# A change to a kernel

A Trainium2 kernel in raw Bass. Each change is traced through the code before it is run; then its result is given, and at the end why.

## The inputs

From the reference program:

~~~python
kernel_name = 'mk_recurrent_d1_jaxref_r4_e9a0b2'
~~~

The reference program's inputs, by name, type and shape:

~~~text
L0_attn_x: float32 [4, 1024, 256]
L0_attn_W_in: float32 [8, 1024, 256]
L0_attn_conv_w: float32 [8, 512, 4]
L0_attn_conv_b: float32 [8, 512]
L0_attn_W_x: float32 [8, 48, 512]
L0_attn_W_dt: float32 [8, 512, 16]
L0_attn_b_dt: float32 [8, 512]
L0_attn_A_log: float32 [8, 512, 16]
L0_attn_D_par: float32 [8, 512]
L0_attn_W_out: float32 [8, 256, 512]
L0_ffn_Wr: float32 [256, 8]
L0_ffn_W1: float32 [8, 256, 1024]
L0_ffn_b1: float32 [8, 1024]
L0_ffn_W2: float32 [8, 1024, 256]
L0_ffn_b2: float32 [8, 256]
~~~

## The kernel

This version passes the check below. Parts that the changes do not touch are left out, as marked.

~~~python
from contextlib import ExitStack
import numpy as np
# ... lines 3 to 8 stand in the diff
P = 128
LAYERS, BATCH, SEQ, D = 8, 4, 1024, 256
INNER, STATES, TAPS, RANK = 512, 16, 4, 16
TOK = BATCH * SEQ
T = 512
TC = T // P
CB = INNER // P
DB = D // P
HALVES = SEQ // T
ITERS = LAYERS * BATCH
UPL = BATCH * HALVES
# ... lines 20 to 25 stand in the diff
ON_GPSIMD = [2, 5, 7, 10, 13]
ON_VECTOR = [n for n in range(STATES) if n not in ON_GPSIMD]
NV, NG = len(ON_VECTOR), len(ON_GPSIMD)
COL_A = 0
COL_W = COL_A + CB * STATES
COL_CB = COL_W + CB * TAPS
COL_DT = COL_CB + CB
# ... lines 33 to 36 left out
FRONT_BANKS = 3
assert FRONT % FRONT_BANKS == 0
FRONT_ACT, FRONT_VEC = FRONT - CB, CB
BACK = CB + DB
SCAN_0 = CB
DBU_0 = 2 * CB
HT_0 = 2 * TC
BACK_0 = BACK * UPL
def act_reads(U, item):
# ... lines 46 to 113 stand in the diff
        sem = lambda name: ctx.enter_context(nc.semaphore(name))
        w_in_sb = sb("w_in_sb", [P, DB, 2 * INNER])
        w_x_sb = sb("w_x_sb", [P, CB, RANK + 2 * STATES])
        w_dt_sb = sb("w_dt_sb", [RANK, INNER])
        w_out_sb = sb("w_out_sb", [P, CB, D])
        params = sb("params", [P, LAYERS, NPAR])
        cur = [sb(f"cur{h}", [P, NPAR]) for h in range(2)]
        u = [sb(f"u{h}", [P, CB, T]) for h in range(2)]
        zs = [sb(f"zs{h}", [P, CB, T]) for h in range(2)]
# ... lines 123 to 126 left out
        alive = sb("alive", [P, T])
# ... lines 128 to 145 left out
        ps_b = ctx.enter_context(nc.psum_tensor("ps_b", [P, 2, T], F32))
        ps_s = ctx.enter_context(nc.psum_tensor("ps_s", [P, 2, INNER], F32))
        ps_f = ctx.enter_context(nc.psum_tensor("ps_f", [P, FRONT_BANKS, 512], F32))
        ps_k = ctx.enter_context(nc.psum_tensor("ps_k", [P, 512], F32))
        par_in, par_set = sem("par_in"), sem("par_set")
        w_in_in, w_x_in, w_out_in = sem("w_in_in"), sem("w_x_in"), sem("w_out_in")
        front_ready, front_act, front_vec = sem("front_ready"), sem("front_act"), sem("front_vec")
        halo_set, xpad_set, conv_step, conv_done = sem("halo_set"), sem("xpad_set"), sem("conv_step"), sem("conv_done")
        th_set, u_done = sem("th_set"), sem("u_done")
        exp_done, log_done, soft_step = sem("exp_done"), sem("log_done"), sem("soft_step")
        delta_done = sem("delta_done")
        over_part = sem("over_part")
        over_set, over_counted, over_read, dead_set = sem("over_set"), sem("over_counted"), sem("over_read"), sem("dead_set")
        alive_set, alive_out, xm_set = sem("alive_set"), sem("alive_out"), sem("xm_set")
        par_exp, pool_waited = sem("par_exp"), sem("pool_waited")
        cur_set, duB_done, duB_turned, decay_done = sem("cur_set"), sem("duB_done"), sem("duB_turned"), sem("decay_done")
        scanned, state_turned, carried = sem("scanned"), sem("state_turned"), sem("carried")
        yv_added, prod_done, yg_added, y_done = sem("yv_added"), sem("prod_done"), sem("yg_added"), sem("y_done")
        back_ready, back_read, gated_done = sem("back_ready"), sem("back_read"), sem("gated_done")
        block = ctx.enter_context(nc.Block())
# ... lines 166 to 172 left out
        def _(sp):
            sp.dma_start(params[:], par).then_inc(par_in, 16)
            def store_alive(U, h, it):
                sp.wait_ge(alive_set, U + 1)
                sp.dma_start(alive_dram[:, bass.ds((it % BATCH) * SEQ + h * T, T)], alive[0:1, :]).then_inc(alive_out, 16)
            def load_in(layer):
                sp.dma_start(w_in_sb[:], w_in[:, :, bass.ds(layer * 2 * INNER, 2 * INNER)]).then_inc(w_in_in, 16)
            def load_x(layer):
                sp.dma_start(w_x_sb[:], w_x[:, :, bass.ds(layer * (RANK + 2 * STATES), RANK + 2 * STATES)]).then_inc(w_x_in, 16)
                sp.dma_start(w_dt_sb[:], w_dt[:, bass.ds(layer * INNER, INNER)]).then_inc(w_x_in, 16)
            def load_out(layer):
                sp.dma_start(w_out_sb[:], w_out[:, :, bass.ds(layer * D, D)]).then_inc(w_out_in, 16)
            def stores(layer):
                for b in range(BATCH):
                    for h in range(HALVES):
                        store_alive((layer * BATCH + b) * HALVES + h, h, b)
            load_in(0)
            load_x(0)
            load_out(0)
            with sp.Fori(1, LAYERS) as layer:
                stores(layer - 1)
                sp.wait_ge(front_ready, (layer * UPL - 1) * FRONT + Z_IN + CB)
                load_in(layer)
                sp.wait_ge(front_ready, (layer * UPL - 1) * FRONT + DT_IN + CB)
                load_x(layer)
                sp.wait_ge(back_ready, layer * UPL * BACK)
                load_out(layer)
            stores(LAYERS - 1)
            sp.wait_ge(alive_out, 16 * LAYERS * UPL)
        @block.gpsimd
        def _(pool):
            def wait_counted(semaphore, count):
                pool.wait_ge(semaphore, count)
                pool.sem_inc(pool_waited, 1)
            def unit(U, h, it, more):
                for n in range(STATES + 2):
                    if n < STATES:
                        for t in range(TC):
                            if n == 0:
                                wait_counted(front_act, act_reads(U, DU_T + t))
                            if t == 0:
                                wait_counted(duB_turned, U * STATES * CB + CB * n + CB)
                            nc.gpsimd.tensor_scalar(duB[n % 2][:, t, :], duT[:, t, :],
                                                    bc[h][:, t * 2 * STATES + n:t * 2 * STATES + n + 1], 1.0,
                                                    ALU.mult, ALU.mult).then_inc(duB_done, 1)
                    if n - 2 in ON_GPSIMD[1:]:
                        g = ON_GPSIMD.index(n - 2)
                        for t in range(TC):
                            pool.wait_ge(prod_done, U * TC * NG + TC * g + t + 1)
                            if g > 1:
                                pool.wait_ge(yg_added, U * TC * (NG - 1) + TC * (g - 2) + t + 1)
                            nc.gpsimd.tensor_tensor(yg[:, t, :], yg[:, t, :], prod[:, t % 2, :], ALU.add).then_inc(yg_added, 1)
            units(pool, unit)
        @block.scalar
        def _(act):
# ... lines 228 to 244 left out
            def relu_abs(U, h, j):
                bias = cur[h][:, COL_DT + j:COL_DT + j + 1]
# ... lines 247 to 291 left out
            def unit(U, h, it, more):
                for n in range(STATES + 1):
                    if n < STATES:
                        for j in range(CB):
# ... lines 296 to 299 left out
                            nc.scalar.activation(decay[:, j, :], delta[h][:, j, :], ACT.Exp,
                                                 scale=cur[h][:, a:a + 1]).then_inc(decay_done, 1)
# ... lines 302 to 502 left out
        def _(pe):
            def bank(U, item):
                before = item - FRONT_BANKS
# ... lines 506 to 512 left out
            def count_over(U, h):
                pe.wait_ge(over_set, U + 1)
                pe.wait_ge(back_read, BACK_0 + BACK * U - (BACK if h == 1 else 2 * BACK))
                for k in range(DB):
                    last = nc.tensor.matmul(ps_k[:], ones_mat[:], xm[:, k, :], start=(k == 0), stop=(k == DB - 1))
                last.then_inc(over_counted, 1)
            def in_proj(U, h, it, item):
# ... lines 520 to 523 left out
                for k in range(DB):
                    last = nc.tensor.matmul(out, w_in_sb[:, k, item * P:(item + 1) * P],
                                            xm[:, k, :], start=(k == 0), stop=(k == DB - 1))
                last.then_inc(front_ready, 1)
            def dt_raw_proj(U, h, it):
# ... lines 529 to 531 left out
                for k in range(CB):
                    last = nc.tensor.matmul(out[0:RANK, :], w_x_sb[:, k, 0:RANK], u[h][:, k, :],
                                            start=(k == 0), stop=(k == CB - 1))
                last.then_inc(front_ready, 1)
            def bc_proj(U, h):
                out = bank(U, BC_IN)
                for t in range(TC):
                    for k in range(CB):
                        last = nc.tensor.matmul(out[:, t * 2 * STATES:(t + 1) * 2 * STATES],
# ... lines 541 to 547 left out
            def turn_du(U, t):
                pe.wait_ge(delta_done, U + 2)
                out = bank(U, DU_T + t)
                for j in range(CB):
                    last = nc.tensor.transpose(out[:, j * P:(j + 1) * P], du[:, j, t * P:(t + 1) * P], ident[:])
# ... lines 553 to 568 left out
            def turn_duB(U, n, j):
# ... lines 570 to 572 left out
                for t in range(TC):
                    last = nc.tensor.transpose(ps_b[:, j % 2, t * P:(t + 1) * P], duB[n % 2][:, t, j * P:(j + 1) * P], ident[:])
                last.then_inc(duB_turned, 1)
            def turn_state(U, n, t):
# ... lines 577 to 585 left out
                for j in range(CB):
                    last = nc.tensor.transpose(ps_s[:, t % 2, j * P:(j + 1) * P], state[n % 2][:, j, t * P:(t + 1) * P], ident[:])
                last.then_inc(state_turned, 1)
            def turn_y(U, j, counts):
                pe.wait_ge(y_done, TC * U + 2 * TC)
                if j == 0:
                    pe.wait_ge(over_read, counts)
                pe.wait_ge(back_read, BACK_0 + BACK * U + j)
                for t in range(TC):
                    last = nc.tensor.transpose(ps_k[:, t * P:(t + 1) * P], yv[:, t, j * P:(j + 1) * P], ident[:])
                last.then_inc(back_ready, 1)
            def out_proj(U, it, k):
# ... lines 598 to 600 left out
                for j in range(CB):
                    last = nc.tensor.matmul(ps_k[:], w_out_sb[:, j, k * P:(k + 1) * P], gated[:, j, :],
                                            start=(j == 0), stop=(j == CB - 1))
                last.then_inc(back_ready, 1)
            def unit(U, h, it, more):
# ... lines 606 to 629 left out
                if h == 1:
                    for j in range(CB):
                        turn_y(U, j, U + 2 if more else U + 1)
                    for k in range(DB):
                        out_proj(U, it, k)
            pe.sem_inc(duB_turned, DBU_0)
            pe.sem_inc(state_turned, HT_0)
            count_over(0, 0)
            for n in range(STATES + 1):
# ... lines 639 to 696 stand in the diff
                sp.dma_start(xt[s % 2][:], x_v[s]).then_inc(x_in[s % 2], 16)
                if s:
                    sp.wait_ge(final, s)
                    sp.dma_start(out_v[s - 1], gate[(s - 1) % 2][:]).then_inc(stored[(s - 1) % 2], 16)
            sp.wait_ge(final, STEPS)
            sp.dma_start(out_v[STEPS - 1], gate[(STEPS - 1) % 2][:]).then_inc(stored[(STEPS - 1) % 2], 16)
            for i in range(2):
# ... lines 704 to 747 stand in the diff
                    for k in range(DB):
                        c = (i % 2) * D + k * P
                        last = nc.tensor.transpose(ps_h[:, (s % 2) * 2 + i // 2, c:c + P],
                                                   clean[s % 2][:, k, i * P:(i + 1) * P], ident[:])
# ... lines 752 to 815 stand in the diff
                    dve.wait_ge(cleaned, s)
                nc.vector.tensor_tensor(valid[:], src, src, ALU.is_equal)
# ... lines 818 to 824 stand in the diff
                if s + 1 < STEPS:
                    clean_up(s + 1)
                dve.wait_ge(s_turned, s + 1)
                dve.wait_ge(gate_set, TC * (s + 1))
                flat = lambda a: a[:].rearrange("p i d -> p (i d)")
# ... lines 830 to 847 stand in the diff
    a = {name.removeprefix("L0_"): np.asarray(v) for name, v in inputs.items()}
    def blocks(w, n):
        w = w.reshape(w.shape[:-2] + (n, P, w.shape[-1]))
        w = w[None] if w.ndim == 3 else w
        return np.ascontiguousarray(w.transpose(2, 1, 0, 3).reshape(P, n, -1))
    by_channel = lambda v: v.reshape(LAYERS, CB, P, -1).transpose(2, 0, 1, 3).reshape(P, LAYERS, -1)
    arrays = {
        "x": a["attn_x"].reshape(TOK, D),
        "w_in": blocks(a["attn_W_in"].transpose(0, 2, 1), DB),
        "w_x": blocks(a["attn_W_x"].transpose(0, 2, 1), CB),
        "w_dt": a["attn_W_dt"].transpose(2, 0, 1).reshape(RANK, LAYERS * INNER),
        "w_out": blocks(a["attn_W_out"].transpose(0, 2, 1), CB),
        "par": np.concatenate([by_channel(a["attn_" + n]) for n in ("A_log", "conv_w", "conv_b", "b_dt", "D_par")], axis=2),
        "wr": blocks(a["ffn_Wr"], DB),
        "w1": blocks(a["ffn_W1"], DB),
        "b1": a["ffn_b1"].reshape(EXPERTS * FB, P).T,
        "w2": blocks(a["ffn_W2"], FB),
        "b2": a["ffn_b2"].reshape(1, EXPERTS * D),
    }
# ... lines 867 to 873 stand in the diff
    got = run_bass_kernel_spmd(nc, [arrays], core_ids=[0])
    return got.results[0]["out"].reshape(BATCH, SEQ, D)
~~~

## The check

Each version is built for the chip and then run in the instruction-level simulator with its race detector on. The run must end, and the outputs must be finite and agree with the reference within bounds. A version can fail by a data race, a semaphore race, a deadlock, NaN or inf, wrong values, a read of memory that it has not written, or a refusal by the build. The simulator fills memory that was never written with NaN and refuses most reads of bytes that still belong to an earlier tile. The race detector takes semaphore waits and drains, with what follows from them, as order. Queue order serves between TensorE's matmuls and transposes, except in the row-tile case below; on another engine it does not order a compute instruction's write after an earlier compute instruction's read, whatever the distance. It also counts as data races, when nothing orders them, two engines on one PSUM bank and 32-partition quadrant, reads included; two matmuls from different row tiles of one tiling mode into one bank and quadrant; and two Pool instructions in which different Q7 cores both read or both write the same 16 partitions, the cores being counted from each operand's start partition. A wait on an engine's compute instruction covers its earlier compute instructions. Most reads of SBUF or PSUM bytes last written under another tensor's name are refused, padding included.

## Change 1, to the kernel above

~~~diff
--- before.py
+++ after.py
@@ -3,6 +3,7 @@
 import concourse.bass as bass
 from concourse import mybir
 F32 = mybir.dt.float32
+I32 = mybir.dt.int32
 ALU = mybir.AluOpType
 ACT = mybir.ActivationFunctionType
 AX_X = mybir.AxisListType.X
@@ -20,6 +21,8 @@
 EXPERTS, FF = 8, 1024
 FB = FF // P
 NTILE = TOK // P
+BLOCKS = (TOK + EXPERTS * (P - 1)) // P
+CONSTS = 4 + EXPERTS + NTILE + BLOCKS
 EPS = 1e-5
 FLT_MAX = float(np.finfo(np.float32).max)
 LIMIT = 1e7
@@ -46,68 +49,315 @@
     return FRONT_ACT * (U + 1) + item + 1 - (CB if item >= Z_IN + CB else 0)
 def vec_reads(U, j):
     return FRONT_VEC * (U + 1) + j + 1
-def normalise(nc, x, xn_dram, xres, ident):
+def experts(nc, x, xs_dram, ys_dram, wr, w1, b1, w2, b2, xres, ident, slot, pmax):
     with ExitStack() as ctx:
-        sb = lambda name, shape: ctx.enter_context(nc.sbuf_tensor(name, shape, F32))
+        sb = lambda name, shape, dt=F32: ctx.enter_context(nc.sbuf_tensor(name, shape, dt))
         sem = lambda name: ctx.enter_context(nc.semaphore(name))
-        xt = sb("ln_x", [P, NTILE, D])
-        stats = sb("ln_stats", [P, NTILE, nc.vector.BN_STATS_DIM])
-        mv = sb("ln_mv", [P, NTILE, 2])
-        std = sb("ln_std", [P, NTILE])
-        rstd = sb("ln_rstd", [P, NTILE])
-        eps = sb("ln_eps", [P, 1])
-        ps = ctx.enter_context(nc.psum_tensor("ln_ps", [P, 4, 512], F32))
-        x_in, id_set, stats_done, mv_done = sem("x_in"), sem("id_set"), sem("stats_done"), sem("mv_done")
-        eps_set, std_done, rstd_done = sem("eps_set"), sem("std_done"), sem("rstd_done")
-        xn_done, turned, kept, xn_out = sem("xn_done"), sem("turned"), sem("kept"), sem("xn_out")
-        block = ctx.enter_context(nc.Block())
-        @block.sync
-        def _(sp):
-            sp.dma_start(xt[:], x.rearrange("(i p) d -> p i d", p=P)).then_inc(x_in, 16)
-            sp.wait_ge(kept, NTILE)
-            sp.dma_start(xn_dram, xres[:]).then_inc(xn_out, 16)
-            sp.wait_ge(xn_out, 16)
-        @block.gpsimd
-        def _(pool):
-            nc.gpsimd.memset(ident[:], 0.0).then_inc(id_set, 1)
-            pool.wait_ge(id_set, 1)
-            nc.gpsimd.affine_select(out=ident[:], in_=ident[:], compare_op=ALU.not_equal, fill=1.0,
-                                    base=0, pattern=[[-1, P]], channel_multiplier=1).then_inc(id_set, 1)
-        @block.vector
-        def _(dve):
-            nc.vector.memset(eps[:], EPS).then_inc(eps_set, 1)
-            dve.wait_ge(x_in, 16)
-            for i in range(NTILE):
-                nc.vector.bn_stats(stats[:, i, :], xt[:, i, :]).then_inc(stats_done, 1)
-            for i in range(NTILE):
-                dve.wait_ge(stats_done, i + 1)
-                nc.vector.bn_aggr(mv[:, i, :], stats[:, i, :]).then_inc(mv_done, 1)
-            dve.wait_ge(std_done, 1)
-            nc.vector.reciprocal(rstd[:], std[:]).then_inc(rstd_done, 1)
-            dve.wait_ge(rstd_done, 1)
-            for i in range(NTILE):
-                nc.vector.tensor_scalar(xt[:, i, :], xt[:, i, :], mv[:, i, 0:1], rstd[:, i:i + 1],
-                                        ALU.subtract, ALU.mult).then_inc(xn_done, 1)
-        @block.scalar
-        def _(act):
-            act.wait_ge(eps_set, 1)
-            act.wait_ge(mv_done, NTILE)
-            nc.scalar.activation(std[:], mv[:, :, 1], ACT.Sqrt, bias=eps[:, 0:1]).then_inc(std_done, 1)
-            for i in range(NTILE):
-                act.wait_ge(turned, i + 1)
-                nc.scalar.activation(xres[:, :, i * P:(i + 1) * P],
-                                     ps[:, i % 4, 0:D].rearrange("p (k t) -> p k t", k=DB),
-                                     ACT.Copy).then_inc(kept, 1)
-        @block.tensor
-        def _(pe):
-            pe.wait_ge(id_set, 2)
-            for i in range(NTILE):
-                pe.wait_ge(xn_done, i + 1)
-                if i >= 4:
-                    pe.wait_ge(kept, i - 3)
-                for k in range(DB):
-                    last = nc.tensor.transpose(ps[:, i % 4, k * P:(k + 1) * P], xt[:, i, k * P:(k + 1) * P], ident[:])
-                last.then_inc(turned, 1)
+        w1_sb = sb("w1_sb", [P, EXPERTS, DB, FF])
+        w2_sb = sb("w2_sb", [P, EXPERTS, FB, D])
+        b1_sb = sb("b1_sb", [P, EXPERTS * FB])
+        b2_sb = sb("b2_sb", [1, EXPERTS * D])
+        wr_sb = sb("wr_sb", [P, DB, EXPERTS])
+        block_of = sb("block_of", [P, BLOCKS], I32)
+        ones_row = sb("ones_row", [1, P])
+        x_in, id_set, early_in, late_in = sem("x_in"), sem("id_set"), sem("early_in"), sem("late_in")
+        small_in, moved = sem("small_in"), sem("moved")
+        xt = w2_sb[:, EXPERTS // 2:].rearrange("p e f d -> p (e f d)").rearrange("p (i d) -> p i d", d=D)
+        with ExitStack() as inner:
+            sb = lambda name, shape, dt=F32: inner.enter_context(nc.sbuf_tensor(name, shape, dt))
+            sem = lambda name: inner.enter_context(nc.semaphore(name))
+            stats = sb("ln_stats", [P, NTILE, nc.vector.BN_STATS_DIM])
+            mv = sb("ln_mv", [P, NTILE, 2])
+            std = sb("ln_std", [P, NTILE])
+            rstd = sb("ln_rstd", [P, NTILE])
+            eps = sb("ln_eps", [P, 1])
+            before = sb("before", [P, P])
+            ones = sb("ones", [P, P])
+            step = sb("step", [P, EXPERTS, NTILE])
+            block_no = sb("block_no", [P, BLOCKS, EXPERTS])
+            order = sb("order", [P, NTILE, EXPERTS])
+            prob = sb("prob", [P, NTILE, EXPERTS])
+            mark = sb("mark", [P, NTILE, EXPERTS])
+            chosen = sb("chosen", [P, EXPERTS, NTILE])
+            best = sb("best", [P, NTILE])
+            total = sb("total", [P, NTILE])
+            upto = sb("upto", [P, EXPERTS, NTILE])
+            place = sb("place", [P, EXPERTS, NTILE])
+            over = sb("over", [P, EXPERTS, NTILE])
+            blocks = sb("blocks", [P, EXPERTS])
+            ends = sb("ends", [P, EXPERTS])
+            starts = sb("starts", [P, EXPERTS])
+            past = sb("past", [P, BLOCKS, EXPERTS])
+            of_block = sb("of_block", [P, BLOCKS])
+            ps = inner.enter_context(nc.psum_tensor("ln_ps", [P, 4, 512], F32))
+            ps_r = inner.enter_context(nc.psum_tensor("ps_r", [P, 512], F32))
+            ps_w = inner.enter_context(nc.psum_tensor("ps_w", [P, 512], F32))
+            ps_n = inner.enter_context(nc.psum_tensor("ps_n", [P, 512], F32))
+            stats_done, mv_done, eps_set, std_done, rstd_done = sem("stats_done"), sem("mv_done"), sem("eps_set"), sem("std_done"), sem("rstd_done")
+            xn_done, turned, kept = sem("xn_done"), sem("turned"), sem("kept")
+            const_set, routed, rs, rexp = sem("const_set"), sem("routed"), sem("rs"), sem("rexp")
+            chosen_set, ranked, ds, slot_set = sem("chosen_set"), sem("ranked"), sem("ds"), sem("slot_set")
+            block = inner.enter_context(nc.Block())
+            @block.sync
+            def _(sp):
+                sp.dma_start(xt, x.rearrange("(i p) d -> p i d", p=P)).then_inc(x_in, 16)
+                sp.dma_start(wr_sb[:], wr).then_inc(small_in, 16)
+                sp.dma_start(b1_sb[:], b1).then_inc(small_in, 16)
+                sp.dma_start(b2_sb[:], b2).then_inc(small_in, 16)
+                for e in range(EXPERTS):
+                    sp.dma_start(w1_sb[:, e], w1[:, :, e * FF:(e + 1) * FF]).then_inc(early_in, 16)
+                for e in range(EXPERTS // 2):
+                    sp.dma_start(w2_sb[:, e], w2[:, :, e * D:(e + 1) * D]).then_inc(early_in, 16)
+            @block.gpsimd
+            def _(pool):
+                nc.gpsimd.memset(ident[:], 0.0).then_inc(id_set, 1)
+                nc.gpsimd.memset(before[:], 1.0).then_inc(const_set, 1)
+                nc.gpsimd.memset(ones[:], 1.0).then_inc(const_set, 1)
+                nc.gpsimd.memset(ones_row[:], 1.0).then_inc(const_set, 1)
+                pool.wait_ge(id_set, 1)
+                nc.gpsimd.affine_select(out=ident[:], in_=ident[:], compare_op=ALU.not_equal, fill=1.0,
+                                        base=0, pattern=[[-1, P]], channel_multiplier=1).then_inc(id_set, 1)
+                pool.wait_ge(const_set, 1)
+                nc.gpsimd.affine_select(out=before[:], in_=before[:], compare_op=ALU.is_lt, fill=0.0,
+                                        base=0, pattern=[[-1, P]], channel_multiplier=1).then_inc(const_set, 1)
+                for e in range(EXPERTS):
+                    nc.gpsimd.memset(order[:, :, e:e + 1], float(EXPERTS - e)).then_inc(const_set, 1)
+                for i in range(NTILE):
+                    nc.gpsimd.memset(step[:, :, i:i + 1], float(i * P)).then_inc(const_set, 1)
+                for b in range(BLOCKS):
+                    nc.gpsimd.memset(block_no[:, b, :], float(b)).then_inc(const_set, 1)
+                pool.wait_ge(slot_set, 1)
+                for i in range(NTILE):
+                    nc.gpsimd.indirect_dma_start(out=xs_dram, out_offset=bass.IndirectOffsetOnAxis(slot[:, i:i + 1], 0),
+                                                 in_=xt[:, i, :], in_offset=None).then_inc(moved, 16)
+            @block.vector
+            def _(dve):
+                nc.vector.memset(eps[:], EPS).then_inc(eps_set, 1)
+                dve.wait_ge(x_in, 16)
+                for i in range(NTILE):
+                    nc.vector.bn_stats(stats[:, i, :], xt[:, i, :]).then_inc(stats_done, 1)
+                for i in range(NTILE):
+                    dve.wait_ge(stats_done, i + 1)
+                    nc.vector.bn_aggr(mv[:, i, :], stats[:, i, :]).then_inc(mv_done, 1)
+                dve.wait_ge(std_done, 1)
+                nc.vector.reciprocal(rstd[:], std[:]).then_inc(rstd_done, 1)
+                dve.wait_ge(rstd_done, 1)
+                for i in range(NTILE):
+                    nc.vector.tensor_scalar(xt[:, i, :], xt[:, i, :], mv[:, i, 0:1], rstd[:, i:i + 1],
+                                            ALU.subtract, ALU.mult).then_inc(xn_done, 1)
+                logits = ps_r[:, 0:NTILE * EXPERTS].rearrange("p (i e) -> p i e", e=EXPERTS)
+                per_token = lambda a: a[:].unsqueeze(2).to_broadcast([P, NTILE, EXPERTS])
+                dve.wait_ge(routed, 1)
+                nc.vector.tensor_reduce(best[:], logits, AX_X, ALU.max).then_inc(rs, 1)
+                dve.wait_ge(rs, 1)
+                nc.vector.tensor_tensor(prob[:], logits, per_token(best), ALU.subtract).then_inc(rs, 1)
+                dve.wait_ge(rexp, 1)
+                nc.vector.tensor_reduce(total[:], prob[:], AX_X, ALU.add).then_inc(rs, 1)
+                dve.wait_ge(rs, 3)
+                nc.vector.reciprocal(total[:], total[:]).then_inc(rs, 1)
+                dve.wait_ge(rs, 4)
+                nc.vector.tensor_tensor(prob[:], prob[:], per_token(total), ALU.mult).then_inc(rs, 1)
+                dve.wait_ge(rs, 5)
+                nc.vector.tensor_reduce(pmax[:], prob[:], AX_X, ALU.max).then_inc(rs, 1)
+                dve.wait_ge(rs, 6)
+                nc.vector.tensor_tensor(mark[:], prob[:], per_token(pmax), ALU.is_ge).then_inc(rs, 1)
+                dve.wait_ge(rs, 7)
+                dve.wait_ge(const_set, CONSTS)
+                nc.vector.tensor_tensor(mark[:], mark[:], order[:], ALU.mult).then_inc(rs, 1)
+                dve.wait_ge(rs, 8)
+                nc.vector.tensor_reduce(best[:], mark[:], AX_X, ALU.max).then_inc(rs, 1)
+                dve.wait_ge(rs, 9)
+                nc.vector.tensor_tensor(chosen[:].rearrange("p e i -> p i e"), mark[:], per_token(best),
+                                        ALU.is_equal).then_inc(chosen_set, 1)
+                counts = ps_n[:, 0:EXPERTS * NTILE].rearrange("p (e i) -> p e i", e=EXPERTS)
+                ranks = ps_w[:, 0:EXPERTS * NTILE].rearrange("p (e i) -> p e i", e=EXPERTS)
+                per_expert = lambda a: a.unsqueeze(2).to_broadcast([P, EXPERTS, NTILE])
+                dve.wait_ge(ranked, 2)
+                for e in range(EXPERTS):
+                    nc.vector.tensor_tensor_scan(upto[:, e, :], ones[:, 0:NTILE], ps_n[:, e * NTILE:(e + 1) * NTILE],
+                                                 0.0, ALU.mult, ALU.add).then_inc(ds, 1)
+                dve.wait_ge(ds, EXPERTS)
+                nc.vector.tensor_tensor(over[:], step[:], per_expert(upto[:, :, NTILE - 1]), ALU.is_lt).then_inc(ds, 1)
+                nc.vector.tensor_tensor(place[:], upto[:], counts, ALU.subtract).then_inc(ds, 1)
+                dve.wait_ge(ds, EXPERTS + 2)
+                nc.vector.tensor_reduce(blocks[:], over[:], AX_X, ALU.add).then_inc(ds, 1)
+                nc.vector.tensor_tensor(place[:], place[:], ranks, ALU.add).then_inc(ds, 1)
+                dve.wait_ge(ds, EXPERTS + 4)
+                nc.vector.tensor_tensor_scan(ends[:], ones[:, 0:EXPERTS], blocks[:], 0.0, ALU.mult, ALU.add).then_inc(ds, 1)
+                dve.wait_ge(ds, EXPERTS + 5)
+                nc.vector.tensor_tensor(starts[:], ends[:], blocks[:], ALU.subtract).then_inc(ds, 1)
+                nc.vector.tensor_tensor(past[:], block_no[:], ends[:].unsqueeze(1).to_broadcast([P, BLOCKS, EXPERTS]), ALU.is_ge).then_inc(ds, 1)
+                dve.wait_ge(ds, EXPERTS + 7)
+                nc.vector.tensor_reduce(of_block[:], past[:], AX_X, ALU.add).then_inc(ds, 1)
+                nc.vector.scalar_tensor_tensor(place[:], per_expert(starts[:]), float(P), place[:], ALU.mult, ALU.add).then_inc(ds, 1)
+                dve.wait_ge(ds, EXPERTS + 9)
+                nc.vector.tensor_tensor(place[:], place[:], chosen[:], ALU.mult).then_inc(ds, 1)
+                nc.vector.tensor_scalar(block_of[:], of_block[:], float(EXPERTS - 1), None, ALU.min).then_inc(ds, 1)
+                dve.wait_ge(ds, EXPERTS + 11)
+                nc.vector.tensor_reduce(total[:], place[:].rearrange("p e i -> p i e"), AX_X, ALU.add).then_inc(ds, 1)
+                dve.wait_ge(ds, EXPERTS + 12)
+                nc.vector.tensor_copy(slot[:], total[:]).then_inc(slot_set, 1)
+            @block.scalar
+            def _(act):
+                act.wait_ge(eps_set, 1)
+                act.wait_ge(mv_done, NTILE)
+                nc.scalar.activation(std[:], mv[:, :, 1], ACT.Sqrt, bias=eps[:, 0:1]).then_inc(std_done, 1)
+                for i in range(NTILE):
+                    act.wait_ge(turned, i + 1)
+                    nc.scalar.activation(xres[:, :, i * P:(i + 1) * P],
+                                         ps[:, i % 4, 0:D].rearrange("p (k t) -> p k t", k=DB),
+                                         ACT.Copy).then_inc(kept, 1)
+                act.wait_ge(rs, 2)
+                nc.scalar.activation(prob[:], prob[:], ACT.Exp).then_inc(rexp, 1)
+            @block.tensor
+            def _(pe):
+                def logits(i):
+                    pe.wait_ge(kept, i + 1)
+                    for k in range(DB):
+                        last = nc.tensor.matmul(ps_r[:, i * EXPERTS:(i + 1) * EXPERTS], xres[:, k, i * P:(i + 1) * P],
+                                                wr_sb[:, k, :], start=(k == 0), stop=(k == DB - 1))
+                    return last
+                pe.wait_ge(id_set, 2)
+                pe.wait_ge(small_in, 48)
+                for i in range(NTILE):
+                    pe.wait_ge(xn_done, i + 1)
+                    if i >= 4:
+                        pe.wait_ge(kept, i - 3)
+                    for k in range(DB):
+                        last = nc.tensor.transpose(ps[:, i % 4, k * P:(k + 1) * P], xt[:, i, k * P:(k + 1) * P], ident[:])
+                    last.then_inc(turned, 1)
+                    if i >= 4:
+                        logits(i - 4)
+                for i in range(NTILE - 4, NTILE):
+                    last = logits(i)
+                last.then_inc(routed, 1)
+                pe.wait_ge(chosen_set, 1)
+                pe.wait_ge(const_set, CONSTS)
+                flat = chosen[:].rearrange("p e i -> p (e i)")
+                nc.tensor.matmul(ps_n[:, 0:EXPERTS * NTILE], ones[:], flat, start=True, stop=True).then_inc(ranked, 1)
+                nc.tensor.matmul(ps_w[:, 0:EXPERTS * NTILE], before[:], flat, start=True, stop=True).then_inc(ranked, 1)
+        with ExitStack() as inner:
+            sb = lambda name, shape, dt=F32: inner.enter_context(nc.sbuf_tensor(name, shape, dt))
+            sem = lambda name: inner.enter_context(nc.semaphore(name))
+            xb = sb("xb", [P, 4, D])
+            xT = sb("xT", [P, 2, DB, P])
+            raw = sb("raw", [P, FF])
+            hid = sb("hid", [P, 2, FB, P])
+            yb = sb("yb", [P, 4, D])
+            ps_x = inner.enter_context(nc.psum_tensor("ps_x", [P, 512], F32))
+            ps_h = inner.enter_context(nc.psum_tensor("ps_h", [P, 2, 512], F32))
+            ps_t = inner.enter_context(nc.psum_tensor("ps_t", [P, FB, P], F32))
+            ps_o = inner.enter_context(nc.psum_tensor("ps_o", [P, 2, 512], F32))
+            xb_in, yb_out = [sem(f"xb_in{k}") for k in range(4)], [sem(f"yb_out{k}") for k in range(4)]
+            x_turned, xT_set, up_ready, raw_set = sem("x_turned"), sem("xT_set"), sem("up_ready"), sem("raw_set")
+            raw_turned, hid_set, down_ready, yb_set = sem("raw_turned"), sem("hid_set"), sem("down_ready"), sem("yb_set")
+            block = inner.enter_context(nc.Block())
+            @block.sync
+            def _(sp):
+                sp.wait_ge(moved, 16 * NTILE)
+                def load(b):
+                    if b >= 4:
+                        sp.wait_ge(x_turned, b - 3)
+                    sp.dma_start(xb[:, b % 4, :], xs_dram[b * P:(b + 1) * P, :]).then_inc(xb_in[b % 4], 16)
+                for b in range(3):
+                    load(b)
+                for e in range(EXPERTS // 2, EXPERTS):
+                    sp.dma_start(w2_sb[:, e], w2[:, :, e * D:(e + 1) * D]).then_inc(late_in, 16)
+                for b in range(BLOCKS):
+                    if b + 3 < BLOCKS:
+                        load(b + 3)
+                    sp.wait_ge(yb_set, b + 1)
+                    sp.dma_start(ys_dram[b * P:(b + 1) * P, :], yb[:, b % 4, :]).then_inc(yb_out[b % 4], 16)
+                for k in range(4):
+                    sp.wait_ge(yb_out[k], 16 * len(range(k, BLOCKS, 4)))
+            @block.tensor
+            def _(pe):
+                def turn_x(b):
+                    pe.wait_ge(xb_in[b % 4], 16 * (b // 4) + 16)
+                    if b >= 2:
+                        pe.wait_ge(xT_set, b - 1)
+                    for k in range(DB):
+                        c = (b % 2) * D + k * P
+                        last = nc.tensor.transpose(ps_x[:, c:c + P], xb[:, b % 4, k * P:(k + 1) * P], ident[:])
+                    last.then_inc(x_turned, 1)
+                def up(b, e):
+                    pe.wait_ge(xT_set, b + 1)
+                    if b:
+                        pe.wait_ge(raw_set, 2 * b)
+                    for c in range(2):
+                        for k in range(DB):
+                            last = nc.tensor.matmul(ps_h[:, c, :], xT[:, b % 2, k, :],
+                                                    w1_sb[:, bass.ds(e, 1), k, c * 512:(c + 1) * 512].rearrange("p a f -> p (a f)"),
+                                                    start=(k == 0), stop=(k == DB - 1))
+                        last.then_inc(up_ready, 1)
+                def turn_raw(b):
+                    if b:
+                        pe.wait_ge(hid_set, FB * b)
+                    for f in range(FB):
+                        if f % 4 == 0:
+                            pe.wait_ge(raw_set, 2 * b + f // 4 + 1)
+                        last = nc.tensor.transpose(ps_t[:, f, :], raw[:, f * P:(f + 1) * P], ident[:])
+                    last.then_inc(raw_turned, 1)
+                def down(b, e):
+                    if b >= 2:
+                        pe.wait_ge(yb_set, b - 1)
+                    for f in range(FB):
+                        pe.wait_ge(hid_set, FB * b + f + 1)
+                        nc.tensor.matmul(ps_o[:, b % 2, 0:D], hid[:, b % 2, f, :],
+                                         w2_sb[:, bass.ds(e, 1), f, :].rearrange("p a d -> p (a d)"), start=(f == 0), stop=False)
+                    nc.tensor.matmul(ps_o[:, b % 2, 0:D], ones_row[:], b2_sb[:, bass.ds(e * D, D)],
+                                     start=False, stop=True).then_inc(down_ready, 1)
+                turn_x(0)
+                pe.wait_ge(early_in, 16 * (EXPERTS + EXPERTS // 2))
+                e_up = None
+                for b in range(BLOCKS + 1):
+                    e_down = e_up
+                    if b < BLOCKS:
+                        e_up = nc.tensor.value_load(block_of[0:1, b:b + 1], min_val=0, max_val=EXPERTS - 1)
+                        up(b, e_up)
+                        if b + 1 < BLOCKS:
+                            turn_x(b + 1)
+                    if b == 1:
+                        pe.wait_ge(late_in, 16 * (EXPERTS - EXPERTS // 2))
+                    if b:
+                        down(b - 1, e_down)
+                    if b < BLOCKS:
+                        turn_raw(b)
+            @block.scalar
+            def _(act):
+                act.wait_ge(small_in, 48)
+                for b in range(BLOCKS):
+                    e = nc.scalar.value_load(block_of[0:1, b:b + 1], min_val=0, max_val=EXPERTS - 1)
+                    act.wait_ge(raw_turned, b + 1)
+                    if b >= 2:
+                        act.wait_ge(down_ready, b - 1)
+                    for f in range(FB):
+                        nc.scalar.activation(hid[:, b % 2, f, :], ps_t[:, f, :], ACT.Gelu,
+                                             bias=b1_sb[:, bass.ds(e * FB + f, 1)]).then_inc(hid_set, 1)
+            @block.vector
+            def _(dve):
+                def keep_x(b):
+                    dve.wait_ge(x_turned, b + 1)
+                    if b >= 2:
+                        dve.wait_ge(up_ready, 2 * (b - 1))
+                    nc.vector.tensor_copy(xT[:, b % 2].rearrange("p k t -> p (k t)"), ps_x[:, (b % 2) * D:(b % 2 + 1) * D]).then_inc(xT_set, 1)
+                def keep_y(b):
+                    dve.wait_ge(down_ready, b + 1)
+                    if b >= 4:
+                        dve.wait_ge(yb_out[b % 4], 16 * (b // 4))
+                    nc.vector.tensor_copy(yb[:, b % 4, :], ps_o[:, b % 2, 0:D]).then_inc(yb_set, 1)
+                keep_x(0)
+                for b in range(BLOCKS):
+                    for c in range(2):
+                        dve.wait_ge(up_ready, 2 * b + c + 1)
+                        if b and c == 0:
+                            dve.wait_ge(raw_turned, b)
+                        nc.vector.tensor_copy(raw[:, c * 512:(c + 1) * 512], ps_h[:, c, :]).then_inc(raw_set, 1)
+                    if b + 1 < BLOCKS:
+                        keep_x(b + 1)
+                    if b:
+                        keep_y(b - 1)
+                keep_y(BLOCKS - 1)
 def mamba(nc, w_in, w_x, w_dt, w_out, par, xres, ident, alive_dram):
     with ExitStack() as ctx:
         sb = lambda name, shape: ctx.enter_context(nc.sbuf_tensor(name, shape, F32))
@@ -639,58 +889,28 @@
                 for part in range(2):
                     front(0, 0, n, 0, part)
             units(pe, unit)
-def experts(nc, x, xn_dram, alive_dram, wr, w1, b1, w2, b2, xres, ident, out):
+def finish(nc, x, ys_dram, alive_dram, slot, pmax, xres, ident, out):
     with ExitStack() as ctx:
-        sb = lambda name, shape: ctx.enter_context(nc.sbuf_tensor(name, shape, F32))
+        sb = lambda name, shape, dt=F32: ctx.enter_context(nc.sbuf_tensor(name, shape, dt))
         sem = lambda name: ctx.enter_context(nc.semaphore(name))
         STEPS = TOK // T
-        HB, OB = 4, 4
-        xn = sb("xn", [P, DB, TOK])
-        wr_sb = sb("wr_sb", [P, DB, EXPERTS])
-        w1_sb = [sb(f"w1_{e}", [P, DB, FF]) for e in range(2)]
-        w2_sb = [sb(f"w2_{e}", [P, FB, D]) for e in range(2)]
-        b1_sb = sb("b1_sb", [P, EXPERTS * FB])
-        b2_sb = sb("b2_sb", [1, EXPERTS * D])
-        ones = sb("ones", [1, P])
-        hid = sb("hid", [P, FB, T])
-        acc = sb("acc", [P, NTILE, D])
-        route = [sb(f"route{i}", [P, NTILE, EXPERTS]) for i in range(2)]
-        order = sb("order", [P, NTILE, EXPERTS])
-        chosen = sb("chosen", [P, NTILE, EXPERTS])
-        best = sb("best", [P, NTILE])
-        total = sb("total", [P, NTILE])
-        pmax = sb("pmax", [P, NTILE])
         alive_row = sb("alive_row", [NTILE, P])
-        alive = sb("alive_t", [P, NTILE])
         xt = [sb(f"xt{i}", [P, TC, D]) for i in range(2)]
+        yt = sb("yt", [P, NTILE, D])
         clean = [sb(f"clean{i}", [P, DB, T]) for i in range(2)]
         valid = sb("valid", [P, DB, T])
         gate = [sb(f"gate{i}", [P, TC, D]) for i in range(2)]
-        ps_h = ctx.enter_context(nc.psum_tensor("ps_h", [P, HB, T], F32))
-        ps_o = ctx.enter_context(nc.psum_tensor("ps_o", [P, OB, 512], F32))
-        small_in, xn_in, w_in, x_in, stored = sem("small_in"), sem("xn_in"), [sem("w0_in"), sem("w1_in")], [sem("x0_in"), sem("x1_in")], [sem("stored0"), sem("stored1")]
-        ones_set, acc_set, order_set, routed, rs, rexp = sem("ones_set"), sem("acc_set"), sem("order_set"), sem("routed"), sem("rs"), sem("rexp")
-        hid_ready, hid_set, out_ready, acc_added = sem("hid_ready"), sem("hid_set"), sem("out_ready"), sem("acc_added")
+        ps_a = ctx.enter_context(nc.psum_tensor("ps_a", [P, 512], F32))
+        ps_h = ctx.enter_context(nc.psum_tensor("ps_f4", [P, 4, T], F32))
+        row_in, fetched, x_in, stored = sem("row_in"), sem("fetched"), [sem("x0_in"), sem("x1_in")], [sem("stored0"), sem("stored1")]
+        row_turned, scaled = sem("row_turned"), sem("scaled")
         cleaned, cstep, s_turned, gate_set, final = sem("cleaned"), sem("cstep"), sem("s_turned"), sem("gate_set"), sem("final")
         block = ctx.enter_context(nc.Block())
         x_v = x.rearrange("(s i p) d -> s p i d", i=TC, p=P)
         out_v = out.rearrange("(s i p) d -> s p i d", i=TC, p=P)
         @block.sync
         def _(sp):
-            sp.dma_start(xn[:], xn_dram).then_inc(xn_in, 16)
-            sp.dma_start(wr_sb[:], wr).then_inc(small_in, 16)
-            sp.dma_start(alive_row[:], alive_dram.rearrange("a (i p) -> (a i) p", p=P)).then_inc(small_in, 16)
-            sp.dma_start(b1_sb[:], b1).then_inc(small_in, 16)
-            sp.dma_start(b2_sb[:], b2).then_inc(small_in, 16)
-            def load(pair, e):
-                sp.dma_start(w1_sb[e][:], w1[:, :, bass.ds((2 * pair + e) * FF, FF)]).then_inc(w_in[e], 16)
-                sp.dma_start(w2_sb[e][:], w2[:, :, bass.ds((2 * pair + e) * D, D)]).then_inc(w_in[e], 16)
-            load(0, 0)
-            load(0, 1)
-            with sp.Fori(1, EXPERTS // 2) as pair:
-                for e in range(2):
-                    sp.wait_ge(out_ready, (2 * pair + e - 1) * STEPS * TC)
-                    load(pair, e)
+            sp.dma_start(alive_row[:], alive_dram.rearrange("a (i p) -> (a i) p", p=P)).then_inc(row_in, 16)
             for s in range(STEPS):
                 if s >= 2:
                     sp.wait_ge(final, s - 1)
@@ -704,44 +924,15 @@
                 sp.wait_ge(stored[i], 16 * STEPS // 2)
         @block.gpsimd
         def _(pool):
-            nc.gpsimd.memset(ones[:], 1.0).then_inc(ones_set, 1)
-            nc.gpsimd.memset(acc[:], 0.0).then_inc(acc_set, 1)
-            for e in range(EXPERTS):
-                nc.gpsimd.memset(order[:, :, e:e + 1], float(EXPERTS - e)).then_inc(order_set, 1)
+            for i in range(NTILE):
+                nc.gpsimd.indirect_dma_start(out=yt[:, i, :], out_offset=None, in_=ys_dram,
+                                             in_offset=bass.IndirectOffsetOnAxis(slot[:, i:i + 1], 0)).then_inc(fetched, 16)
         @block.tensor
         def _(pe):
-            pe.wait_ge(xn_in, 16)
-            pe.wait_ge(small_in, 64)
-            pe.wait_ge(ones_set, 1)
-            for i in range(NTILE):
-                for k in range(DB):
-                    last = nc.tensor.matmul(ps_o[:, 0, i * EXPERTS:(i + 1) * EXPERTS], xn[:, k, i * P:(i + 1) * P],
-                                            wr_sb[:, k, :], start=(k == 0), stop=(k == DB - 1))
-            last = nc.tensor.transpose(ps_o[:, 1, 0:NTILE], alive_row[:], ident[0:NTILE, 0:NTILE])
-            last.then_inc(routed, 1)
-            pe.wait_ge(rs, 1)
-            with pe.Fori(0, EXPERTS // 2) as pair:
-                for e in range(2):
-                    with pe.Fori(0, STEPS) as s:
-                        pe.wait_ge(w_in[e], 32 * pair + 32)
-                        g = (2 * pair + e) * STEPS + s
-                        for f in range(FB):
-                            pe.wait_ge(hid_set, FB * g + f + 1)
-                            for k in range(DB):
-                                last = nc.tensor.matmul(ps_h[:, f % HB, :], w1_sb[e][:, k, f * P:(f + 1) * P],
-                                                        xn[:, k, bass.ds(s * T, T)], start=(k == 0), stop=(k == DB - 1))
-                            last.then_inc(hid_ready, 1)
-                        pe.wait_ge(hid_set, FB * g + FB + HB)
-                        for i in range(TC):
-                            pe.wait_ge(acc_added, TC * g + i + 1 + ACC_0 - OB)
-                            for f in range(FB):
-                                nc.tensor.matmul(ps_o[:, i, 0:D], hid[:, f, i * P:(i + 1) * P], w2_sb[e][:, f, :],
-                                                 start=(f == 0), stop=False)
-                            nc.tensor.matmul(ps_o[:, i, 0:D], ones[:], b2_sb[:, bass.ds((2 * pair + e) * D, D)],
-                                             start=False, stop=True).then_inc(out_ready, 1)
+            pe.wait_ge(row_in, 16)
+            nc.tensor.transpose(ps_a[:, 0:NTILE], alive_row[:], ident[0:NTILE, 0:NTILE]).then_inc(row_turned, 1)
             for s in range(STEPS):
                 pe.wait_ge(cleaned, s + 1)
-                pe.wait_ge(hid_set, FB * EXPERTS * STEPS + HB)
                 if s >= 2:
                     pe.wait_ge(final, s - 1)
                 for i in range(TC):
@@ -752,64 +943,18 @@
                 last.then_inc(s_turned, 1)
         @block.scalar
         def _(act):
-            act.wait_ge(rs, 1)
-            nc.scalar.activation(route[0][:], route[0][:], ACT.Exp).then_inc(rexp, 1)
-            act.wait_ge(small_in, 64)
-            act.sem_inc(hid_set, HB)
-            with act.Fori(0, EXPERTS) as e:
-                with act.Fori(0, STEPS) as s:
-                    for f in range(FB):
-                        act.wait_ge(hid_ready, (e * STEPS + s) * FB + f + 1)
-                        nc.scalar.activation(hid[:, f, :], ps_h[:, f % HB, :], ACT.Gelu,
-                                             bias=b1_sb[:, bass.ds(e * FB + f, 1)]).then_inc(hid_set, 1)
-            act.wait_ge(acc_added, ACC_0 + EXPERTS * NTILE)
-            act.wait_ge(rs, ROUTE_STEPS)
+            act.wait_ge(scaled, 1)
             for s in range(STEPS):
                 if s >= 2:
                     act.wait_ge(stored[s % 2], 16 * (s // 2))
                 for i in range(TC):
                     t = s * TC + i
-                    nc.scalar.activation(gate[s % 2][:, i, :], acc[:, t, :], ACT.Silu, scale=pmax[:, t:t + 1]).then_inc(gate_set, 1)
+                    act.wait_ge(fetched, 16 * NTILE)
+                    nc.scalar.activation(gate[s % 2][:, i, :], yt[:, t, :], ACT.Silu, scale=pmax[:, t:t + 1]).then_inc(gate_set, 1)
         @block.vector
         def _(dve):
-            over = lambda a: a[:].unsqueeze(2).to_broadcast([P, NTILE, EXPERTS])
-            logits = ps_o[:, 0, 0:NTILE * EXPERTS].rearrange("p (i e) -> p i e", e=EXPERTS)
-            dve.wait_ge(routed, 1)
-            nc.vector.tensor_copy(alive[:], ps_o[:, 1, 0:NTILE])
-            nc.vector.tensor_reduce(best[:], logits, AX_X, ALU.max).then_inc(cstep, 1)
-            dve.wait_ge(cstep, 1)
-            nc.vector.tensor_tensor(route[0][:], logits, over(best), ALU.subtract).then_inc(rs, 1)
-            dve.wait_ge(rexp, 1)
-            nc.vector.tensor_reduce(total[:], route[0][:], AX_X, ALU.add).then_inc(rs, 1)
-            dve.wait_ge(rs, 2)
-            nc.vector.reciprocal(total[:], total[:]).then_inc(rs, 1)
-            dve.wait_ge(rs, 3)
-            nc.vector.tensor_tensor(route[0][:], route[0][:], over(total), ALU.mult).then_inc(rs, 1)
-            dve.wait_ge(rs, 4)
-            nc.vector.tensor_reduce(pmax[:], route[0][:], AX_X, ALU.max).then_inc(rs, 1)
-            dve.wait_ge(rs, 5)
-            nc.vector.tensor_tensor(route[1][:], route[0][:], over(pmax), ALU.is_ge).then_inc(rs, 1)
-            dve.wait_ge(rs, 6)
-            dve.wait_ge(order_set, EXPERTS)
-            nc.vector.tensor_tensor(route[1][:], route[1][:], order[:], ALU.mult).then_inc(rs, 1)
-            dve.wait_ge(rs, 7)
-            nc.vector.tensor_reduce(best[:], route[1][:], AX_X, ALU.max).then_inc(rs, 1)
-            dve.wait_ge(rs, 8)
-            nc.vector.tensor_tensor(chosen[:], route[1][:], over(best), ALU.is_equal).then_inc(rs, 1)
-            dve.wait_ge(small_in, 64)
-            nc.vector.tensor_tensor(pmax[:], pmax[:], alive[:], ALU.mult).then_inc(rs, 1)
-            dve.wait_ge(rs, ROUTE_STEPS)
-            dve.wait_ge(acc_set, 1)
-            dve.sem_inc(acc_added, ACC_0)
-            with dve.Fori(0, EXPERTS) as e:
-                with dve.Fori(0, STEPS) as s:
-                    for i in range(TC):
-                        a = acc[:, bass.ds(s * TC + i, 1), :].rearrange("p a d -> p (a d)")
-                        dve.wait_ge(out_ready, (e * STEPS + s) * TC + i + 1)
-                        dve.wait_ge(acc_added, (e * STEPS + s) * TC + i + 1)
-                        nc.vector.scalar_tensor_tensor(
-                            a, ps_o[:, i, 0:D], chosen[:, bass.ds(s * TC + i, 1), bass.ds(e, 1)].rearrange("p a e -> p (a e)"),
-                            a, ALU.mult, ALU.add).then_inc(acc_added, 1)
+            dve.wait_ge(row_turned, 1)
+            nc.vector.tensor_tensor(pmax[:], pmax[:], ps_a[:, 0:NTILE], ALU.mult).then_inc(scaled, 1)
             def clean_up(s):
                 src = xres[:, :, s * T:(s + 1) * T]
                 if s:
@@ -818,7 +963,7 @@
                 if s >= 2:
                     dve.wait_ge(s_turned, s - 1)
                 nc.vector.tensor_scalar(clean[s % 2][:], src, -FLT_MAX, FLT_MAX, ALU.max, ALU.min).then_inc(cstep, 1)
-                dve.wait_ge(cstep, s + 2 + max(s - 1, 0))
+                dve.wait_ge(cstep, s + 1 + max(s - 1, 0))
                 nc.vector.tensor_tensor(clean[s % 2][:], clean[s % 2][:], valid[:], ALU.mult).then_inc(cleaned, 1)
             clean_up(0)
             for s in range(STEPS):
@@ -830,18 +975,18 @@
                 nc.vector.tensor_tensor(flat(gate[s % 2]), flat(gate[s % 2]),
                                         ps_h[:, (s % 2) * 2:(s % 2) * 2 + 2, :].rearrange("p b c -> p (b c)"),
                                         ALU.mult).then_inc(cstep, 1)
-                dve.wait_ge(cstep, min(s + 2, STEPS) + s + 2)
+                dve.wait_ge(cstep, min(s + 2, STEPS) + s + 1)
                 dve.wait_ge(x_in[s % 2], 16 * (s // 2 + 1))
                 nc.vector.tensor_tensor(gate[s % 2][:], gate[s % 2][:], xt[s % 2][:], ALU.add).then_inc(final, 1)
-ACC_0 = NTILE
-ROUTE_STEPS = 10
-def program(nc, x, w_in, w_x, w_dt, w_out, par, wr, w1, b1, w2, b2, xn_dram, alive_dram, out):
+def program(nc, x, w_in, w_x, w_dt, w_out, par, wr, w1, b1, w2, b2, xs_dram, ys_dram, alive_dram, out):
     with ExitStack() as ctx:
         xres = ctx.enter_context(nc.sbuf_tensor("xres", [P, DB, TOK], F32))
         ident = ctx.enter_context(nc.sbuf_tensor("ident", [P, P], F32))
-        normalise(nc, x, xn_dram, xres, ident)
+        slot = ctx.enter_context(nc.sbuf_tensor("slot", [P, NTILE], I32))
+        pmax = ctx.enter_context(nc.sbuf_tensor("pmax", [P, NTILE], F32))
+        experts(nc, x, xs_dram, ys_dram, wr, w1, b1, w2, b2, xres, ident, slot, pmax)
         mamba(nc, w_in, w_x, w_dt, w_out, par, xres, ident, alive_dram)
-        experts(nc, x, xn_dram, alive_dram, wr, w1, b1, w2, b2, xres, ident, out)
+        finish(nc, x, ys_dram, alive_dram, slot, pmax, xres, ident, out)
 def kernel(**inputs):
     import concourse.bacc as bacc
     from concourse.bass_utils import run_bass_kernel_spmd
@@ -867,7 +1012,8 @@
     arrays = {name: np.ascontiguousarray(v) for name, v in arrays.items()}
     nc = bacc.Bacc("TRN2", target_bir_lowering=False, num_devices=1)
     args = [nc.dram_tensor(name, v.shape, F32, kind="ExternalInput").ap() for name, v in arrays.items()]
-    args.append(nc.dram_tensor("xn_dram", (P, DB, TOK), F32, kind="Internal").ap())
+    args.append(nc.dram_tensor("xs_dram", (BLOCKS * P, D), F32, kind="Internal").ap())
+    args.append(nc.dram_tensor("ys_dram", (BLOCKS * P, D), F32, kind="Internal").ap())
     args.append(nc.dram_tensor("alive_dram", (1, TOK), F32, kind="Internal").ap())
     args.append(nc.dram_tensor("out", (TOK, D), F32, kind="ExternalOutput").ap())
     program(nc, *args)
~~~

### Trace

1. The diff, in order.
- `I32`, `BLOCKS`, `CONSTS`: BLOCKS = (4096 + 8·127)//128 = 39; CONSTS = 4+8+32+39 = 83.
- `normalise` goes. The new `experts` runs first, as two blocks. Block one does layer norm, logits, slots and a scatter to `xs_dram`; banks `ln_ps` 4, `ps_r`, `ps_w`, `ps_n`; semaphores `rs`, `ds`, `const_set`, `moved`.
- Block two runs 39 blocks of 128 rows through one expert each, into `ys_dram`; `xb`, `xT`, `raw`, `hid`, `yb`; `ps_x`, `ps_h`, `ps_t`, `ps_o`.
- `finish` replaces the old expert function; it gathers `yt` by `slot`. The `cstep` waits drop by 1.
- `program` and `kernel` take `xs_dram`, `ys_dram` [4992, 256], `slot`, `pmax`.

2. Space. The outer tensors are w1 65536 + w2 65536 + xres 32768 + b2 8192 + about 1756 = 173788 B. Block one adds about 13.5 KB; block two adds 4096+2048+4096+8192+4096 = 22528, total 196316 B, under 208 KiB. PSUM holds 7, 7 and 5 banks. `mamba` gains 256 B from `slot` and `pmax`; its full total is left out.

3. The alias `xt`. `w2_sb[:, 4:]` is 4·8·256 = 32·256 elements, so `xt[:, i, :]` fits. Can late weights overwrite rows still being scattered? SP does `wait_ge(moved, 16 * NTILE)` before the late loads, which is the full 512.

4. Constants. Pool increments `const_set` 3 (memsets) + 1 (select) + 8 + 32 + 39 = 83, equal to CONSTS. `before` keeps 1 where p − j < 0, so `before[k, m]` is 1 for k < m, which as the stationary operand gives the rank of token m within its tile.

5. Routing chain. `rs` goes 1 (best), 2 (subtract), then `rexp`, 3 total, 4 reciprocal, 5 multiply, 6 pmax, 7 mark, 8 order, 9 best. Each reader waits for exactly its producer. Each `logits(i)` group starts and ends before the next, so `start` clearing bits in `ps_r` harms no open group. ACT frees `ln_ps` bank i%4 through `kept` ≥ i−3. Both `ranked` matmuls write banks of their own, and DVE waits for 2.

6. Slot chain. Scans give `ds` 8; `over` and `place` make 10; 12 after `blocks` and `place`; `ends` 13; `starts` and `past` 15; then 17, 19, 20. The waits read EXPERTS+2, +4, +5, +7, +9, +11, +12, which match. For n_e = 500, `over` counts steps 0, 128, 256, 384, so 4 blocks. `slot` = 128·start + tokens before it: distinct, below 4992. Each VectorE instruction takes at most one PSUM tensor, so the PSUM input limit holds.

7. Block two, `ps_x`, a single bank used in two halves. Does `turn_x(b + 1)` write while `keep_x(b)` reads? In PE order `up(b)` comes first and waits `xT_set` ≥ b+1, which is the end of `keep_x(b)`. For b = 0 that is 1, for b = 20 it is 21. No collision.

8. The other banks. `up(b)` waits `raw_set` ≥ 2b, so both `ps_h` banks were read. `turn_raw(b)` waits `hid_set` ≥ 8b, so ACT finished `ps_t`. `down(b)` waits `yb_set` ≥ b−1, so `ps_o[b % 2]` was copied out. `raw` is rewritten after `raw_turned` ≥ b. `xT` slot b%2 waits `up_ready` ≥ 2(b−1), and `hid` slot waits `down_ready` ≥ b−1.

9. DMA rings. `xb` slot b%4 is reloaded after `x_turned` ≥ b−3; each slot has its own semaphore, awaited at 16(b//4)+16. `yb` slot waits `yb_out[b%4]` ≥ 16(b//4). This follows the Trainium skill's DMA page: one semaphore per in-flight slot, full count awaited.

10. Hang? At b = 0 SP loads block 3 and waits `yb_set` ≥ 1. PE runs up(0), turn_x(1), turn_raw(0), up(1), turn_x(2), down(0) after `late_in` 64, whose loads SP issued earlier. DVE does raw(0), keep_x(1), raw(1), keep_x(2), keep_y(0). A middle trip b = 20 needs load 23, issued after `x_turned` ≥ 20. The last trip b = 39 runs only down(38). No cycle appears.

11. Contents of `xs_dram`. Who writes row r before `sp.dma_start(xb[:, b % 4, :], xs_dram[b * P:(b + 1) * P, :])`? The only writer is the `indirect_dma_start(out=xs_dram, ...)` loop, 32 scatters of 128 rows, so 4096 distinct rows. The loads cover all 39·128 = 4992 rows. So 896 rows have no writer. `xs_dram` is `kind="Internal"`, no input fills it, and no memset or DMA clears it.

12. Can a mask or bound skip those rows? `for b in range(BLOCKS)` is a Python loop with no condition. `block_of` is clamped to 7, which only picks weights. With n_e = 500, rows 500 to 511 of that expert's run stay unwritten. If every n_e were a multiple of 128, 7 whole blocks at the end would be loaded unwritten. So every routing result meets this.

13. What follows the read. Were the reads unchecked, NaN fill would enter `xb` through the DMA; `turn_x` would read it, `keep_x` copy it, `up` multiply it, and `raw`, `hid` and `yb` carry it. Tokens are rows of the product, so a pure transpose would keep it to padding rows, and `slot` never fetches those. The outputs might then be finite, yet the unwritten bytes are still read.

14. `finish`. `fetched` is awaited at 512 before ACT reads `yt`. `scaled` orders `pmax` before its use as a scale. The old `best` reduction took one `cstep` increment; it is gone, and both waits drop by one: for s = 0, `s + 1 + 0` = 1. `ident` is whole since block one. `ys_dram` stores were all awaited through `yb_out`.

15. Weighing. Slots, banks, counts and order close on printed lines. The one fault is the load of 896 rows of `xs_dram` that nothing wrote, certain on every schedule and reached in block two of `experts`. The forecast is a refusal as a read of never-written memory; the same fault could instead be reported as NaN on the way. A pass would need unwritten padding to be tolerated throughout.

Verdict before the run: it reads memory that it has not written, or goes out of bounds (chance of passing: 14 in 100).

### Result

The version was refused by the build.

~~~text
AssertionError: affine_select: compare_op=is_lt must be one of is_gt, is_ge, is_equal, not_equal, the comparisons TENSOR_SCALAR_AFFINE_SELECT encodes (neuron-cc: NCC_IXCG808 "Unimplemented ALU opcode"); for < / <= negate base, channel_multiplier and the pattern steps and use is_gt / is_ge
  line 1019, in kernel: program(nc, *args)
  line 987, in program: experts(nc, x, xs_dram, ys_dram, wr, w1, b1, w2, b2, xres, ident, slot, pmax)
  line 111, in experts: @block.gpsimd
  line 121, in _: nc.gpsimd.affine_select(out=before[:], in_=before[:], compare_op=ALU.is_lt, fill=0.0,
~~~

## Trying a fix

No step found the refusal: step 4 accepted `before` from its predicate alone. The message says `affine_select` encodes only is_gt, is_ge, is_equal and not_equal, and line 121, set off by the change, passes `ALU.is_lt`. That line keeps 1.0 where p - j < 0. Negating pattern and multiplier gives j - p > 0, the same triangle with `ALU.is_gt`, and the matmul stays as it is. The other printed `affine_select`, for `ident`, uses not_equal and is allowed. The refusal hid the fault of steps 11 and 12: 39·128 = 4992 rows of `xs_dram` are loaded and 4096 scattered, so 896 are unwritten. A repair must write them first: 39 stores of a zero tile, awaited at 16·39 = 624 before any scatter, leave slots and block count unchanged.

~~~diff
--- before.py
+++ after.py
@@ -90,4 +90,5 @@
             past = sb("past", [P, BLOCKS, EXPERTS])
             of_block = sb("of_block", [P, BLOCKS])
+            xs_zero = sb("xs_zero", [P, D])
             ps = inner.enter_context(nc.psum_tensor("ln_ps", [P, 4, 512], F32))
             ps_r = inner.enter_context(nc.psum_tensor("ps_r", [P, 512], F32))
@@ -98,4 +99,5 @@
             const_set, routed, rs, rexp = sem("const_set"), sem("routed"), sem("rs"), sem("rexp")
             chosen_set, ranked, ds, slot_set = sem("chosen_set"), sem("ranked"), sem("ds"), sem("slot_set")
+            xs_zero_set, xs_cleared = sem("xs_zero_set"), sem("xs_cleared")
             block = inner.enter_context(nc.Block())
             @block.sync
@@ -109,4 +111,7 @@
                 for e in range(EXPERTS // 2):
                     sp.dma_start(w2_sb[:, e], w2[:, :, e * D:(e + 1) * D]).then_inc(early_in, 16)
+                sp.wait_ge(xs_zero_set, 1)
+                for b in range(BLOCKS):
+                    sp.dma_start(xs_dram[b * P:(b + 1) * P, :], xs_zero[:]).then_inc(xs_cleared, 16)
             @block.gpsimd
             def _(pool):
@@ -115,10 +120,11 @@
                 nc.gpsimd.memset(ones[:], 1.0).then_inc(const_set, 1)
                 nc.gpsimd.memset(ones_row[:], 1.0).then_inc(const_set, 1)
+                nc.gpsimd.memset(xs_zero[:], 0.0).then_inc(xs_zero_set, 1)
                 pool.wait_ge(id_set, 1)
                 nc.gpsimd.affine_select(out=ident[:], in_=ident[:], compare_op=ALU.not_equal, fill=1.0,
                                         base=0, pattern=[[-1, P]], channel_multiplier=1).then_inc(id_set, 1)
                 pool.wait_ge(const_set, 1)
-                nc.gpsimd.affine_select(out=before[:], in_=before[:], compare_op=ALU.is_lt, fill=0.0,
-                                        base=0, pattern=[[-1, P]], channel_multiplier=1).then_inc(const_set, 1)
+                nc.gpsimd.affine_select(out=before[:], in_=before[:], compare_op=ALU.is_gt, fill=0.0,
+                                        base=0, pattern=[[1, P]], channel_multiplier=-1).then_inc(const_set, 1)
                 for e in range(EXPERTS):
                     nc.gpsimd.memset(order[:, :, e:e + 1], float(EXPERTS - e)).then_inc(const_set, 1)
@@ -128,4 +134,5 @@
                     nc.gpsimd.memset(block_no[:, b, :], float(b)).then_inc(const_set, 1)
                 pool.wait_ge(slot_set, 1)
+                pool.wait_ge(xs_cleared, 16 * BLOCKS)
                 for i in range(NTILE):
                     nc.gpsimd.indirect_dma_start(out=xs_dram, out_offset=bass.IndirectOffsetOnAxis(slot[:, i:i + 1], 0),
~~~

The new comparison is one the message allows and keeps the same strict triangle. Zeros reach all 4992 rows before Pool scatters, so the loads meet only written, finite rows. `const_set` still ends at 83, since `xs_zero` has its own semaphore; block one gains 1 KiB and stays below block two's total. The risk lies in calls the build had not reached, such as `value_load`, the scans and the indirect DMAs, and in the left-out space total of `mamba`. A pass is somewhat likelier than not. Chance of passing: 60 in 100.

The patched version passed the check.

The run confirms that the patched version builds and passes; it was not run on a chip. The `is_gt` select cures the refusal with the same mask. The zero stores were not tested alone, so "A repair must write them first" rests on the check's rule and the count of 896 rows, not on a run. They clear all 4992 rows, 4096 of which are written again, and scatters now wait for that.

## Why change 1 failed

The rule comes from the message: the instruction behind `affine_select` encodes a short list of comparisons, and a less-than test is written as its mirror image. Before the change, the `ident` select in `normalise` used an operation on that list, so it was not refused. The assertion fires while `experts` is being traced.

On a chip. The build refuses this version, so no program exists and nothing reaches a chip.

The trace in hindsight. The forecast was wrong. Step 4 is the place. It read the select only for its result, "`before` keeps 1 where p − j < 0", and never asked whether the instruction can encode `ALU.is_lt`. The printed code gave a cue: the other printed select uses `ALU.not_equal`, so `is_lt` was new to this instruction, although `ALU.is_lt` in a `tensor_tensor` also computes `over`. The accepted list itself is not printed before the run.

Step 15 ranked the `xs_dram` read first and called it "The one fault". A build refusal comes before any simulated read. Steps 11 and 12 recount correctly. The patched version clears those rows, but no run shows how the checker would have reported them.

To carry over. When a change adds an `affine_select` with a comparison that the kernel's other selects do not use, check that comparison against the four that the instruction encodes before tracing what it computes. For a less-than or less-or-equal test the message gives a form that builds: base, pattern steps and `channel_multiplier` negated, with `is_gt` or `is_ge`.
